# Layer-1 value projection moved to another PSUM bank and earlier in the step, with the ScalarE order of the layer-1 loop rearranged

A Trainium2 kernel in raw Bass, reviewed for correctness before it was run.

## The reference

~~~python
import numpy as np
import jax
import jax.numpy as jnp
def _softmax(x, axis=-1):
    return jax.nn.softmax(x, axis=axis)
def _gelu(x):
    return jax.nn.gelu(x, approximate=True)
def _silu(x):
    return jax.nn.silu(x)
def _sigmoid(x):
    return jax.nn.sigmoid(x)
def _layernorm(x, axis=-1, eps=1e-05):
    m = jnp.mean(x, axis=axis, keepdims=True)
    v = jnp.var(x, axis=axis, keepdims=True)
    return (x - m) / jnp.sqrt(v + eps)
def _scatter_add(tgt, idx, src, axis=0):
    return tgt.at[idx].add(src)
def _segment_sum(src, seg, n):
    return jax.ops.segment_sum(src, seg, n)
kernel_name = 'mk_early_fusion_d2_tok_img1024_r4_016a52'
def setup_inputs(seed: int=0):
    np.random.seed(seed)
    _w = jnp.asarray
    def _rec_inputs():
        import jax
        import jax.numpy as jnp
        _rk = jax.random.key(seed)
        x = -0.00016672 + 0.999947 * jax.random.normal(jax.random.fold_in(_rk, 1), (32, 3, 96, 96), jnp.float32)
        txt = 0.501581 + 0.625929 * jax.random.normal(jax.random.fold_in(_rk, 2), (32, 32, 256), jnp.float32)
        return (x, txt)
    x, txt = _rec_inputs()
    def _L0_tok_setup():
        import jax, jax.numpy as jnp
        import numpy as np
        key = jax.random.key(seed)
        kx, kw, kpos = jax.random.split(key, 3)
        B, C, H, W = (64, 3, 96, 96)
        p, dim = (16, 256)
        n_patches = H // p * (W // p)
        x = jax.random.normal(kx, (B, C, H, W), dtype=jnp.float32)
        w = jax.random.normal(kw, (dim, C * p * p), dtype=jnp.float32) * 0.02
        b = jnp.zeros((dim,), dtype=jnp.float32)
        cls_token = jnp.ones((dim,), dtype=jnp.float32)
        pos = jax.random.uniform(kpos, (n_patches + 1, dim), dtype=jnp.float32)
        return {'x': x, 'w': w, 'b': b, 'cls_token': cls_token, 'pos': pos, 'patch_size': p}
    _L0_tok_all = _L0_tok_setup()
    _L0_tok_in = {k: v for k, v in _L0_tok_all.items() if k in ('w', 'b', 'cls_token', 'pos')}
    del _L0_tok_all
    def _L0_attn_setup():
        import jax, jax.numpy as jnp
        import numpy as np
        B, S, D, H = (4, 512, 256, 16)
        DH = D // H
        key = jax.random.key(seed)
        ks = jax.random.split(key, 9)
        sc = 0.02
        return {'x': jax.random.normal(ks[0], (B, S, D), jnp.float32), 'WQ': jax.random.normal(ks[1], (D, D), jnp.float32) * sc, 'bQ': jax.random.normal(ks[2], (D,), jnp.float32) * sc, 'WK': jax.random.normal(ks[3], (D, D), jnp.float32) * sc, 'bK': jax.random.normal(ks[4], (D,), jnp.float32) * sc, 'WV': jax.random.normal(ks[5], (D, D), jnp.float32) * sc, 'bV': jax.random.normal(ks[6], (D,), jnp.float32) * sc, 'WO': jax.random.normal(ks[7], (DH, D), jnp.float32) * sc, 'bO': jax.random.normal(ks[8], (D,), jnp.float32) * sc}
    _L0_attn_all = _L0_attn_setup()
    _L0_attn_in = {k: v for k, v in _L0_attn_all.items() if k in ('WQ', 'bQ', 'WK', 'bK', 'WV', 'bV', 'WO', 'bO')}
    del _L0_attn_all
    def _L0_ffn_setup():
        import jax, jax.numpy as jnp
        import numpy as np
        B, S, D, H, E = (4, 512, 256, 512, 8)
        key = jax.random.key(seed)
        ks = jax.random.split(key, 8)
        scale = 0.02
        return {'x': jax.random.normal(ks[0], (B, S, D), dtype=jnp.float32), 'Wr': jax.random.normal(ks[1], (D, E), dtype=jnp.float32) * scale, 'br': jnp.zeros((E,), dtype=jnp.float32), 'W1': jax.random.normal(ks[2], (E, D, H), dtype=jnp.float32) * scale, 'b1': jnp.zeros((E, H), dtype=jnp.float32), 'W2': jax.random.normal(ks[3], (E, H, D), dtype=jnp.float32) * scale, 'b2': jnp.zeros((E, D), dtype=jnp.float32)}
    _L0_ffn_all = _L0_ffn_setup()
    _L0_ffn_in = {k: v for k, v in _L0_ffn_all.items() if k in ('Wr', 'br', 'W1', 'b1', 'W2', 'b2')}
    del _L0_ffn_all
    def _L1_attn_setup():
        import jax, jax.numpy as jnp
        import numpy as np
        D_MODEL = 256
        N_HEADS = 16
        D_HEAD = D_MODEL // N_HEADS
        key = jax.random.key(seed)
        ks = jax.random.split(key, 5)
        B, T = (4, 512)
        return {'x': jax.random.normal(ks[0], (B, T, D_MODEL), dtype=jnp.float32), 'c_attn_w': jax.random.normal(ks[1], (D_MODEL, 3 * D_MODEL), dtype=jnp.float32) * 0.02, 'c_attn_b': jax.random.normal(ks[2], (3 * D_MODEL,), dtype=jnp.float32) * 0.02, 'c_proj_w': jax.random.normal(ks[3], (D_MODEL, D_MODEL), dtype=jnp.float32) * 0.02, 'c_proj_b': jax.random.normal(ks[4], (D_MODEL,), dtype=jnp.float32) * 0.02}
    _L1_attn_all = _L1_attn_setup()
    _L1_attn_in = {k: v for k, v in _L1_attn_all.items() if k in ('c_attn_w', 'c_attn_b', 'c_proj_w', 'c_proj_b')}
    del _L1_attn_all
    def _L1_ffn_setup():
        import jax, jax.numpy as jnp
        import numpy as np
        B, S, D_MODEL, D_HIDDEN = (4, 512, 256, 1024)
        def act_quant(x):
            scale = 127.0 / jnp.clip(jnp.max(jnp.abs(x), axis=-1, keepdims=True), 1e-05)
            return jnp.clip(jnp.round(x * scale), -128, 127) / scale
        def weight_quant(w):
            scale = 1.0 / jnp.clip(jnp.mean(jnp.abs(w)), 1e-05)
            return jnp.clip(jnp.round(w * scale), -1, 1) / scale
        def bit_linear(x, w):
            xq = x + jax.lax.stop_gradient(act_quant(x) - x)
            wq = w + jax.lax.stop_gradient(weight_quant(w) - w)
            return jnp.einsum('bsd,hd->bsh', xq, wq)
        def depthwise_conv1d(x_bcl, w, b):
            y = jax.lax.conv_general_dilated(x_bcl, w, window_strides=(1,), padding=[(1, 1)], dimension_numbers=('NCH', 'OIH', 'NCH'), feature_group_count=x_bcl.shape[1])
            return y + b[None, :, None]
        key = jax.random.key(seed)
        ks = jax.random.split(key, 5)
        lim1 = 1.0 / np.sqrt(D_MODEL)
        lim2 = 1.0 / np.sqrt(D_HIDDEN)
        limc = 1.0 / np.sqrt(3.0)
        return {'x': jax.random.normal(ks[0], (B, S, D_MODEL), dtype=jnp.float32), 'w1': jax.random.uniform(ks[1], (D_HIDDEN, D_MODEL), jnp.float32, -lim1, lim1), 'conv_w': jax.random.uniform(ks[2], (D_HIDDEN, 1, 3), jnp.float32, -limc, limc), 'conv_b': jax.random.uniform(ks[3], (D_HIDDEN,), jnp.float32, -limc, limc), 'w2': jax.random.uniform(ks[4], (D_MODEL, D_HIDDEN), jnp.float32, -lim2, lim2)}
    _L1_ffn_all = _L1_ffn_setup()
    _L1_ffn_in = {k: v for k, v in _L1_ffn_all.items() if k in ('w1', 'conv_w', 'conv_b', 'w2')}
    del _L1_ffn_all
    return {'x': x, 'txt': txt, 'L0_tok_w': _L0_tok_in['w'], 'L0_tok_b': _L0_tok_in['b'], 'L0_tok_cls_token': _L0_tok_in['cls_token'], 'L0_tok_pos': _L0_tok_in['pos'], 'L0_attn_WQ': _L0_attn_in['WQ'], 'L0_attn_bQ': _L0_attn_in['bQ'], 'L0_attn_WK': _L0_attn_in['WK'], 'L0_attn_bK': _L0_attn_in['bK'], 'L0_attn_WV': _L0_attn_in['WV'], 'L0_attn_bV': _L0_attn_in['bV'], 'L0_attn_WO': _L0_attn_in['WO'], 'L0_attn_bO': _L0_attn_in['bO'], 'L0_ffn_Wr': _L0_ffn_in['Wr'], 'L0_ffn_br': _L0_ffn_in['br'], 'L0_ffn_W1': _L0_ffn_in['W1'], 'L0_ffn_b1': _L0_ffn_in['b1'], 'L0_ffn_W2': _L0_ffn_in['W2'], 'L0_ffn_b2': _L0_ffn_in['b2'], 'L1_attn_c_attn_w': _L1_attn_in['c_attn_w'], 'L1_attn_c_attn_b': _L1_attn_in['c_attn_b'], 'L1_attn_c_proj_w': _L1_attn_in['c_proj_w'], 'L1_attn_c_proj_b': _L1_attn_in['c_proj_b'], 'L1_ffn_w1': _L1_ffn_in['w1'], 'L1_ffn_conv_w': _L1_ffn_in['conv_w'], 'L1_ffn_conv_b': _L1_ffn_in['conv_b'], 'L1_ffn_w2': _L1_ffn_in['w2']}
def reference(x, txt, L0_tok_w, L0_tok_b, L0_tok_cls_token, L0_tok_pos, L0_attn_WQ, L0_attn_bQ, L0_attn_WK, L0_attn_bK, L0_attn_WV, L0_attn_bV, L0_attn_WO, L0_attn_bO, L0_ffn_Wr, L0_ffn_br, L0_ffn_W1, L0_ffn_b1, L0_ffn_W2, L0_ffn_b2, L1_attn_c_attn_w, L1_attn_c_attn_b, L1_attn_c_proj_w, L1_attn_c_proj_b, L1_ffn_w1, L1_ffn_conv_w, L1_ffn_conv_b, L1_ffn_w2):
    import jax
    import jax.numpy as jnp
    def _L0_tok_ref(x, w, b, cls_token, pos, patch_size):
        import jax, jax.numpy as jnp
        import numpy as np
        B, C, H, W = x.shape
        p = patch_size
        Hp, Wp = (H // p, W // p)
        dim = w.shape[0]
        patches = x.reshape(B, C, Hp, p, Wp, p).transpose(0, 2, 4, 1, 3, 5).reshape(B, Hp * Wp, C * p * p)
        tokens = jnp.einsum('bnf,df->bnd', patches, w) + b
        cls = jnp.broadcast_to(cls_token, (B, 1, dim))
        emb = jnp.concatenate([cls, tokens], axis=1)
        return emb + pos
    def _L0_attn_ref(x, WQ, bQ, WK, bK, WV, bV, WO, bO):
        import jax, jax.numpy as jnp
        import numpy as np
        B, S, D, H = (4, 512, 256, 16)
        DH = D // H
        b, s, d = x.shape
        h, dh = (H, DH)
        Q = (x @ WQ + bQ).reshape(b, s, h, dh).transpose(0, 2, 1, 3)
        K = (x @ WK + bK).reshape(b, s, h, dh).transpose(0, 2, 1, 3)
        V = (x @ WV + bV).reshape(b, s, h, dh).transpose(0, 2, 1, 3)
        scale = jnp.sqrt(jnp.float32(dh))
        scores = jnp.einsum('bhqd,bhkd->bhqk', Q, K) / scale
        causal = jnp.tril(jnp.ones((s, s), dtype=bool))
        scores = jnp.where(causal, scores, jnp.float32(-100000.0))
        A = jax.nn.softmax(scores, axis=-1)
        Z = jnp.einsum('bhqk,bhkd->bhqd', A, V)
        out = jnp.einsum('bhsd,de->bse', Z, WO) + jnp.float32(h) * bO
        return out
    def _L0_ffn_ref(x, Wr, br, W1, b1, W2, b2):
        import jax, jax.numpy as jnp
        import numpy as np
        B, S, D, H, E = (4, 512, 256, 512, 8)
        d = x.shape[-1]
        tokens = x.reshape(-1, d)
        logits = tokens @ Wr + br
        probs = jax.nn.softmax(logits, axis=-1)
        expert = jnp.argmax(probs, axis=-1)
        max_prob = jnp.take_along_axis(probs, expert[:, None], axis=-1)
        h = jax.nn.relu(jnp.einsum('td,edh->teh', tokens, W1) + b1[None])
        y = jnp.einsum('teh,ehd->ted', h, W2) + b2[None]
        out = jnp.take_along_axis(y, expert[:, None, None], axis=1)[:, 0, :]
        return (out * max_prob).reshape(x.shape)
    def _L1_attn_ref(x, c_attn_w, c_attn_b, c_proj_w, c_proj_b):
        import jax, jax.numpy as jnp
        import numpy as np
        D_MODEL = 256
        N_HEADS = 16
        D_HEAD = D_MODEL // N_HEADS
        B, T, D = x.shape
        H, Dh = (N_HEADS, D_HEAD)
        qkv = x @ c_attn_w + c_attn_b
        q, k, v = jnp.split(qkv, 3, axis=-1)
        q = q.reshape(B, T, H, Dh).transpose(0, 2, 1, 3)
        k = k.reshape(B, T, H, Dh).transpose(0, 2, 1, 3)
        v = v.reshape(B, T, H, Dh).transpose(0, 2, 1, 3)
        scale = Dh ** (-0.5)
        scores = jnp.einsum('bhqd,bhkd->bhqk', q, k) * scale
        causal = jnp.tril(jnp.ones((T, T), dtype=bool))
        scores = jnp.where(causal[None, None], scores, jnp.float32(-jnp.inf))
        weights = jax.nn.softmax(scores, axis=-1)
        out = jnp.einsum('bhqk,bhkd->bhqd', weights, v)
        out = out.transpose(0, 2, 1, 3).reshape(B, T, D)
        out = out @ c_proj_w + c_proj_b
        return out
    def _L1_ffn_ref(x, w1, conv_w, conv_b, w2):
        import jax, jax.numpy as jnp
        import numpy as np
        B, S, D_MODEL, D_HIDDEN = (4, 512, 256, 1024)
        def act_quant(x):
            scale = 127.0 / jnp.clip(jnp.max(jnp.abs(x), axis=-1, keepdims=True), 1e-05)
            return jnp.clip(jnp.round(x * scale), -128, 127) / scale
        def weight_quant(w):
            scale = 1.0 / jnp.clip(jnp.mean(jnp.abs(w)), 1e-05)
            return jnp.clip(jnp.round(w * scale), -1, 1) / scale
        def bit_linear(x, w):
            xq = x + jax.lax.stop_gradient(act_quant(x) - x)
            wq = w + jax.lax.stop_gradient(weight_quant(w) - w)
            return jnp.einsum('bsd,hd->bsh', xq, wq)
        def depthwise_conv1d(x_bcl, w, b):
            y = jax.lax.conv_general_dilated(x_bcl, w, window_strides=(1,), padding=[(1, 1)], dimension_numbers=('NCH', 'OIH', 'NCH'), feature_group_count=x_bcl.shape[1])
            return y + b[None, :, None]
        h = bit_linear(x, w1)
        h = depthwise_conv1d(h.transpose(0, 2, 1), conv_w, conv_b)
        h = h.transpose(0, 2, 1)
        h = jax.nn.silu(h)
        return bit_linear(h, w2)
    h = _L0_tok_ref(x, L0_tok_w, L0_tok_b, L0_tok_cls_token, L0_tok_pos, 16)
    h = jnp.concatenate([h, txt], axis=1)
    h = h + _L0_attn_ref(_layernorm(h, axis=-1), L0_attn_WQ, L0_attn_bQ, L0_attn_WK, L0_attn_bK, L0_attn_WV, L0_attn_bV, L0_attn_WO, L0_attn_bO)
    h = h + _L0_ffn_ref(_layernorm(h, axis=-1), L0_ffn_Wr, L0_ffn_br, L0_ffn_W1, L0_ffn_b1, L0_ffn_W2, L0_ffn_b2)
    h = h + _L1_attn_ref(_layernorm(h, axis=-1), L1_attn_c_attn_w, L1_attn_c_attn_b, L1_attn_c_proj_w, L1_attn_c_proj_b)
    h = h + _L1_ffn_ref(_layernorm(h, axis=-1), L1_ffn_w1, L1_ffn_conv_w, L1_ffn_conv_b, L1_ffn_w2)
    return h
_drawn_inputs = setup_inputs
def setup_inputs(seed=0):
    import zlib
    import numpy as np
    out = dict(_drawn_inputs(seed))
    spreads = {'L0_tok_b': (0.0, 0.1),
     'L0_tok_cls_token': (1.0, 0.2),
     'L0_ffn_br': (0.0, 0.3),
     'L0_ffn_b1': (0.0, 0.8),
     'L0_ffn_b2': (0.0, 0.342)}
    factors = {'L0_attn_WQ': 8.0,
     'L0_attn_bQ': 24.463,
     'L0_attn_WK': 8.0,
     'L0_attn_bK': 64.0,
     'L0_attn_bV': 6.384,
     'L0_ffn_W1': 2.751,
     'L1_attn_c_attn_b': 6.616}
    for name, (base, spread) in spreads.items():
        noise = np.random.default_rng([zlib.crc32(name.encode()), seed]).standard_normal(out[name].shape)
        drawn = base * np.exp(spread * noise) if base else spread * noise
        out[name] = jnp.asarray(drawn.astype(out[name].dtype))
    for name, factor in factors.items():
        out[name] = (out[name] * factor).astype(out[name].dtype)
    return out
~~~

## The kernel before

This version passed the check below.

Parts that the change does not touch are left out, as marked.

~~~python
from contextlib import ExitStack
import numpy as np
import concourse.bass as bass
from concourse import mybir
F32 = mybir.dt.float32
BF16 = mybir.dt.bfloat16
I32 = mybir.dt.int32
ALU = mybir.AluOpType
ACT = mybir.ActivationFunctionType
X = mybir.AxisListType.X
B, T, D = 32, 69, 256
IMG = 37
PAIRS = B // 2
H, DH = 16, 16
KC = D // 128
FEAT = 768
FC = FEAT // 128
HPB = 128 // DH
QG = 14
NG = 5
TP = NG * QG
SR = HPB * QG
AHEAD = 3
UNITS = 4
E, HID = 8, 512
HC = HID // 128
CAP = 2304
TILES = (B * T + E * 127) // 128
TPAIRS = (TILES + 1) // 2
ROWS = B * T
NO_LIST = E * CAP
HF = 1024
HFC = HF // 128
MASKED = -1e30
EPS = 1e-5
MAGIC = 1.5 * 2.0 ** 23
LAGS = 2
BANKS0 = dict(
    a=[("turn_o", 2), ("embed", 0), ("turn_x2", 2), ("logits", 2), ("turn_x", 0), ("rank", 2), ("k", 0)],
    b=[("project", 2), ("turn_e", 0), ("v", 0)],
    c=[("q", 0)],
    d=[("attend0", 1)],
    e=[("scores0", 1), ("scores2", 1)],
    f=[("scores1", 1), ("scores3", 1)],
    g=[("turn_p0", 1), ("turn_p1", 1), ("turn_p2", 1), ("turn_p3", 1)],
)
BANKS0["h"] = BANKS0["g"]
BANKS0["i"] = [("attend1", 1)]
BANKS1 = dict(
    BANKS0,
    a=[("turn_o", 2), ("turn_x", 0), ("k", 0), ("turn_x2", 2)],
    b=[("ffn_out", 4), ("project", 2), ("spread2", 3), ("v", 0)],
    c=[("q", 0), ("turn_max", 3), ("hidden0", 2), ("hidden3", 2)],
    d=[("attend0", 1), ("spread1", 2)],
    e=[("hidden1", 2)],
    f=[("hidden2", 2)],
)
HIDDEN_BANKS = "cefc"
GROUPS = [(0, 2), (2, 4), (4, 6), (6, 8)]
LAGS1 = 4
def live(s, lag, n):
    return not isinstance(s, int) or 0 <= s - lag < n
def reads(s, order, stage, done=False, n=PAIRS):
    at = [name for name, _ in order].index(stage) + (1 if done else 0)
    if not isinstance(s, int):
        return s * len(order) + sum((1 if k < at else 0) - lag for k, (_, lag) in enumerate(order))
    return sum(min(max(s - lag + (1 if k < at else 0), 0), n) for k, (_, lag) in enumerate(order))
def in_tiles(p, k):
    return not isinstance(p, int) or 2 * p + k < TILES
def wait(eng, sem, value):
    if not isinstance(value, int) or value > 0:
        eng.wait_ge(sem, value)
def steps(eng, n, lags, body):
# ... lines 74 to 92 left out
def program(nc, a, out):
    ctx = ExitStack()
    with ctx:
        def sb(name, shape, dt=F32):
            return ctx.enter_context(nc.sbuf_tensor(name, shape, dt))
        def sem(name):
            return ctx.enter_context(nc.semaphore(name))
        banks = {k: ctx.enter_context(nc.psum_tensor(f"bank_{k}", [128, 512], F32)) for k in "abcdefgh"}
# ... lines 101 to 103 left out
        rows = nc.dram_tensor("expert_rows", (ROWS + 1, D), F32, kind="Internal").ap()
        lists = nc.dram_tensor("expert_lists", (E * CAP + 128, 1), I32, kind="Internal").ap()
        results = nc.dram_tensor("expert_results", (TILES * 128, D), F32, kind="Internal").ap()
# ... lines 107 to 115 left out
        base, tok_bias = base_t[0:IMG, 0:D], base_t[0:IMG, D:2 * D]
        wqkv = sb("wqkv", [128, KC, 3 * D])
        wo0 = sb("wo0", [DH + 1, D])
        wo1 = sb("wo1", [128, KC, D])
        qk_bias = sb("qk_bias", [128, 2, 2, KC])
# ... lines 121 to 194 left out
        NW = HFC * 2 * TP
# ... lines 196 to 235 left out
        NAMES = ("h_made x_made x_turned q_made k_made v_made scores_made p_turned attended o_turned projected "
                 "x2_made x2_turned var1_made rstd1_made var2_made rstd2_made qbd_made v_ready q_ready "
                 "max_made diff_made prob_made o_made rden_made ln_chain").split()
        LS = [{n: sem(f"{n}_{l}") for n in NAMES} for l in range(2)]
        BS = [{k: sem(f"bank_{k}_read_{l}") for k in "abcdefghi"} for l in range(2)]
# ... lines 241 to 270 left out
        FN = ("quant_chain quantized diag1_made x2_turned_b spread1_made hidden_made conv_mid conv_prev conv_next tanh_made "
              "z_made zmax_made max_turned diag2_chain spread2_made z_rounded z_int ffn_made out_ready out_stored").split()
        F = {n: sem(f"ffn_{n}") for n in FN}
# ... lines 274 to 279 left out
        def _(sp):
# ... lines 281 to 295 left out
            sp.dma_start(v_bias[:, 1, :], a["bv1"].partition_broadcast(T)).then_inc(attn0_w_in, 16)
            sp.dma_start(wo0[0:DH, :], a["wo0"]).then_inc(attn0_w_in, 16)
            sp.dma_start(wo0[DH:DH + 1, :], a["bo0"].unsqueeze(0)).then_inc(attn0_w_in, 16)
            sp.dma_start(wr[:, :, :], a["wr"]).then_inc(attn0_w_in, 16)
            sp.dma_start(br[:, :], a["br"].partition_broadcast(T)).then_inc(attn0_w_in, 16)
# ... lines 301 to 313 left out
            def store_tokens(p):
                sp.wait_ge(LS[0]["x2_made"], 2 * p + 2)
                sp.dma_start(rows[bass.ds(2 * T * p, 2 * T), :].rearrange("(b t) d -> t b d", b=2),
                             x2[:]).then_inc(rows_stored, 16)
            with sp.Fori(0, PAIRS) as p:
                store_tokens(p)
# ... lines 320 to 322 left out
            sp.dma_start(patches[:, E * HID:E * (HID + D)], a["b2"].partition_broadcast(128)).then_inc(expert_w_in, 16)
            sp.wait_ge(LS[0]["v_made"], PAIRS)
            sp.dma_start(wqkv[:], a["wqkv1"]).then_inc(attn1_w_in, 16)
            def store_rows(p):
                sp.wait_ge(F["out_ready"], p + 1)
# ... lines 328 to 335 left out
        def _(pool):
            S = LS[0]
            nc.gpsimd.memset(values_t[:, :], 1.0).then_inc(clears_done, 1)
            nc.gpsimd.memset(xt[:, :, :, T:TP], 0.0).then_inc(clears_done, 1)
            nc.gpsimd.memset(zs[:, :, DH:DH + 1], float(H)).then_inc(clears_done, 1)
            nc.gpsimd.memset(seen[:, :], 0.0).then_inc(clears_done, 1)
            pool.wait_ge(consts_in, 48)
# ... lines 343 to 442 left out
        def _(act):
# ... lines 444 to 446 left out
            def softmax_exp(S, p, u):
                act.wait_ge(S["diff_made"], UNITS * p + u + 1)
                wait(act, S["p_turned"], UNITS * p + u - 1)
                act.activation(prob[u % 2][:], diff[u % 2][:], ACT.Exp, scale=DH ** -0.5).then_inc(S["prob_made"], 1)
            def move_pt(S, BK, p, u):
                act.wait_ge(S["p_turned"], UNITS * p + u + 1)
# ... lines 453 to 484 left out
            def move_k(S, BK, p, L):
# ... lines 486 to 491 left out
                ins.then_inc(BK["a"], 1)
            def normed(S, which, dst, p):
                act.wait_ge(S[("rstd1_made", "rstd2_made")[which]], 4 * p + 4)
                if which == 0:
# ... lines 496 to 579 left out
            act.wait_ge(attn1_w_in, 16 * 4)
            S, BK, order = LS[1], BS[1], BANKS1
            def middle_tap(p, g):
                j0, j1 = GROUPS[g]
                bank = HIDDEN_BANKS[g]
                act.wait_ge(BK[bank], reads(p + 2, order[bank], f"hidden{g}", done=True))
                wait(act, F["z_made"], p)
                for j in range(j0, j1):
                    act.activation(yc[:, j, :, 0:T], hs[:, j, :, 0:T], ACT.Identity, bias=conv[:, j, 3:4],
                                   scale=conv[:, j, 1:2]).then_inc(F["conv_mid"], 1)
            def round_z(p):
                act.wait_ge(BK["b"], reads(p + 3, order["b"], "spread2", done=True))
                act.activation(z[:, :, :, 0:T], z[:, :, :, 0:T], ACT.Identity,
                               bias=cf[:, CF.at("rounding")][:, 0:1]).then_inc(F["z_rounded"], 1)
                wait(act, F["z_rounded"], p + 1)
                wait(act, F["ffn_made"], p)
                act.activation(zb[:, :, :, 0:T], z[:, :, :, 0:T], ACT.Identity,
                               bias=cf[:, CF.at("rounding")][:, 1:2]).then_inc(F["z_int"], 1)
            def body1(s):
                if live(s, 0, PAIRS):
                    wait(act, y_gathered, 32 * s + 32)
                    for b in range(2):
                        ins = act.activation(yg[:, b, :], yg[:, b, :], ACT.Copy, scale=gate[:, bass.ds(2 * s + b, 1)])
                    ins.then_inc(y_gated, 1)
                if live(s, 2, PAIRS):
                    move_ot(S, BK, s - 2, 1)
                if live(s, 1, PAIRS):
                    softmax_exp(S, s - 1, 0)
                    move_pt(S, BK, s - 1, 0)
                    softmax_exp(S, s - 1, 1)
                if live(s, 3, PAIRS):
                    middle_tap(s - 3, 3)
                if live(s, 1, PAIRS):
                    move_pt(S, BK, s - 1, 1)
                    softmax_exp(S, s - 1, 2)
                if live(s, 0, PAIRS):
                    normed(S, 0, xn, s)
                if live(s, 3, PAIRS):
                    p = s - 3
                    wait(act, F["conv_next"], HFC * (p + 1))
                    wait(act, F["z_int"], p)
                    act.activation(z[:, :, :, 0:T], yc[:, :, :, 0:T], ACT.Tanh, scale=0.5).then_inc(F["tanh_made"], 1)
                if live(s, 0, PAIRS):
                    move_xt(S, BK, s)
                if live(s, 1, PAIRS):
                    move_pt(S, BK, s - 1, 2)
                if live(s, 0, PAIRS):
                    move_q(S, BK, s, 1)
                if live(s, 1, PAIRS):
                    softmax_exp(S, s - 1, 3)
                if live(s, 2, PAIRS):
                    normed(S, 1, x2, s - 2)
                if live(s, 1, PAIRS):
                    move_pt(S, BK, s - 1, 3)
                if live(s, 0, PAIRS):
                    move_k(S, BK, s, 1)
                if live(s, 2, PAIRS):
                    p = s - 2
                    act.wait_ge(S["x2_turned"], p + 1)
                    wait(act, F["hidden_made"], len(GROUPS) * p)
                    act.activation(x2tb[:, :, :, 0:T],
                                   banks["a"][:].bitcast(BF16)[:, 0:KC * 2 * TP].rearrange("p (c b t) -> p c b t", c=KC, b=2)[:, :, :, 0:T],
                                   ACT.Copy).then_inc(BK["a"], 1)
                    act.wait_ge(F["spread1_made"], p + 1)
                    wait(act, BK["c"], reads(s - 1, order["c"], "hidden3", done=True))
                    act.activation(s1b[:], spread_cols[0].rearrange("p (b t) -> p b t", b=2), ACT.Copy).then_inc(BK["d"], 1)
                if live(s, 2, PAIRS):
                    middle_tap(s - 2, 0)
                if live(s, 3, PAIRS):
                    round_z(s - 3)
                if live(s, 2, PAIRS):
                    middle_tap(s - 2, 1)
                    middle_tap(s - 2, 2)
            steps(act, PAIRS, LAGS1, body1)
        @block.vector
        def _(dve):
            S, BK, order = LS[0], BS[0], BANKS0
            dve.wait_ge(consts_in, 48)
            dve.wait_ge(clears_done, 4)
# ... lines 659 to 661 left out
            dve.wait_ge(attn0_w_in, 16 * 8)
            def norms_before(s, which, order=(("x2", 2), ("x", 0))):
                return reads(s, order, ("x", "x2")[which], done=True)
            def softmax_shift(S, BK, p, u):
                bank = "ef"[u % 2]
                dve.wait_ge(S["scores_made"], UNITS * p + u + 1)
                sc = banks[bank][0:SR, 0:NG * T].rearrange("r (g k) -> r g k", g=NG)
                dve.tensor_reduce(rowmax[:, u % 2, :], sc, X, ALU.max).then_inc(S["max_made"], 1)
                wait(dve, S["prob_made"], UNITS * p + u - 1)
# ... lines 671 to 683 left out
            def attend_out(S, BK, p, b, L):
                dve.wait_ge(S["attended"], UNITS * p + 2 * b + 2)
                o = heads_out[b][:, 0:H * (DH + 1)].rearrange("t (h d) -> t h d", h=H)
                dve.reciprocal(rden[:, b, :], o[:, :, DH]).then_inc(S["rden_made"], 1)
                wait(dve, S["o_turned"], p)
                dve.wait_ge(S["rden_made"], 2 * p + b + 1)
                dve.tensor_tensor(on[:, b, :].rearrange("t (h d) -> t h d", h=H), o[:, :, 0:DH],
                                  rden[:, b, :].unsqueeze(2).broadcast_to([T, H, DH]), ALU.mult).then_inc(BK["di"[b]], 1)
                if L == 0:
                    dve.wait_ge(BK["di"[b]], p + 1)
                    dve.tensor_reduce(zs[:, b, 0:DH], on[:, b, :].rearrange("t (h d) -> t d h", h=H),
                                      X, ALU.add).then_inc(S["o_made"], 1)
            def move_v(S, BK, p, L):
                dve.wait_ge(S["v_made"], p + 1)
                wait(dve, S["attended"], UNITS * p)
                dve.tensor_tensor(
                    vv[:, :, :, 0:DH], banks["b"][0:T, :].rearrange("t (b h d) -> t b h d", b=2, h=H),
                    v_bias[:, L, :].rearrange("t (h d) -> t h d", h=H).unsqueeze(1).broadcast_to([T, 2, H, DH]),
                    ALU.add).then_inc(BK["b"], 1)
            def body(s):
                if live(s, 1, PAIRS):
                    softmax_shift(S, BK, s - 1, 0)
                    softmax_shift(S, BK, s - 1, 1)
                if live(s, 2, PAIRS):
                    p = s - 2
                    dve.wait_ge(S["projected"], p + 1)
                    hp = h[:, bass.ds(2 * p, 2), :]
                    dve.tensor_tensor(hp, banks["b"][0:T, :].rearrange("t (b d) -> t b d", b=2), hp,
                                      ALU.add).then_inc(BK["b"], 1)
                    dve.wait_ge(BK["b"], reads(s, order["b"], "project", done=True))
                    moments(S, 1, row_of, p, norms_before(s, 1))
                if live(s, 1, PAIRS):
                    softmax_shift(S, BK, s - 1, 2)
                if live(s, 0, PAIRS):
# ... lines 718 to 761 left out
                if live(s, 0, PAIRS):
                    move_v(S, BK, s, 0)
            steps(dve, PAIRS, LAGS, body)
            c = Chain(dve, table_chain, 0, 22)
# ... lines 766 to 828 left out
            def scale_hidden(p, g):
# ... lines 830 to 834 left out
                dve.tensor_tensor(
                    hs[:, j0:j1, :, 0:T],
                    banks[bank][:, 0:(j1 - j0) * 2 * TP].rearrange("p (j b t) -> p j b t", b=2, t=TP)[:, :, :, 0:T],
                    s1b[:].unsqueeze(1).broadcast_to([128, j1 - j0, 2, T]), ALU.mult).then_inc(BK[bank], 1)
            def outer_taps(p, g):
                for j in range(*GROUPS[g]):
# ... lines 841 to 847 left out
            NORMS = (("x", 0), ("x2", 2))
            def body1(s):
# ... lines 850 to 853 left out
                if live(s, 4, PAIRS):
# ... lines 855 to 859 left out
                    ins.then_inc(BK["b"], 1)
                    dve.wait_ge(BK["b"], reads(s, order["b"], "ffn_out", done=True))
                    carry_wait(dve).then_inc(F["out_ready"], 1)
                if live(s, 3, PAIRS):
# ... lines 864 to 877 left out
                if live(s, 2, PAIRS):
# ... lines 879 to 882 left out
                    dve.tensor_tensor(hp, banks["b"][0:T, :].rearrange("t (b d) -> t b d", b=2), hp,
                                      ALU.add).then_inc(BK["b"], 1)
                    dve.wait_ge(BK["b"], reads(s, order["b"], "project", done=True))
                    moments(S, 1, row_of, p, norms_before(s, 1, NORMS))
                if live(s, 3, PAIRS):
# ... lines 888 to 898 left out
                if live(s, 2, PAIRS):
                    c = Chain(dve, F["quant_chain"], s - 2, 6)
                    dve.wait_ge(S["x2_made"], 2 * (s - 2) + 2)
                    c.put(dve.tensor_reduce(am[:, 0, :], x2[:], X, ALU.max, apply_absolute_value=True))
                if live(s, 3, PAIRS):
                    c3 = Chain(dve, F["diag2_chain"], s - 3, 5)
# ... lines 905 to 924 left out
                if c:
                    c.written()
                    for b in range(2):
                        ins = dve.tensor_scalar(x2[:, b, :], x2[:, b, :], qs[:, 0, b:b + 1], MAGIC, ALU.mult, ALU.add)
                    c.put(ins)
                if c3:
                    c3.written()
                    wait(dve, F["spread2_made"], s - 3)
                    c3.put(dve.tensor_tensor(diag[:, 1], ident[0:T, 0:T].unsqueeze(1).broadcast_to([T, 2, T]),
                                             qs[:, 2, :].unsqueeze(2).broadcast_to([T, 2, T]), ALU.mult))
                    c3.put(dve.tensor_scalar(qs[:, 3, :], am[:, 1, :], f_mean[0:T, 1:2], 1.0 / 254.0, ALU.mult, ALU.mult))
                if c:
                    p = s - 2
                    c.written()
                    wait(dve, S["x2_turned"], p)
                    dve.tensor_scalar(xq[:], x2[:], -MAGIC, 127.0, ALU.add, ALU.min).then_inc(F["quantized"], 1)
                    c(dve.tensor_scalar(qs[:, 1, :], am[:, 0, :], f_mean[0:T, 0:1], 1.0 / 127.0, ALU.mult, ALU.mult))
                    wait(dve, F["spread1_made"], p)
                    dve.tensor_tensor(diag[:, 0], ident[0:T, 0:T].unsqueeze(1).broadcast_to([T, 2, T]),
                                      qs[:, 1, :].unsqueeze(2).broadcast_to([T, 2, T]), ALU.mult).then_inc(F["diag1_made"], 1)
                    c.end()
                if c3:
                    c3.end()
                if live(s, 1, PAIRS):
                    attend_out(S, BK, s - 1, 1, 1)
                if live(s, 3, PAIRS):
                    p = s - 3
                    dve.wait_ge(F["spread2_made"], p + 1)
                    dve.tensor_tensor(z[:, :, :, 0:T], z[:, :, :, 0:T],
                                      spread_cols[1].rearrange("p (b t) -> p b t", b=2).unsqueeze(1).broadcast_to([128, HFC, 2, T]),
                                      ALU.mult).then_inc(BK["b"], 1)
                if live(s, 2, PAIRS):
                    scale_hidden(s - 2, 0)
                    scale_hidden(s - 2, 1)
                    outer_taps(s - 2, 0)
                    scale_hidden(s - 2, 2)
                if live(s, 0, PAIRS):
                    move_v(S, BK, s, 1)
            steps(dve, PAIRS, LAGS1, body1)
        @block.tensor
        def _(pe):
            mm = nc.tensor.matmul
            S, BK, order = LS[0], BS[0], BANKS0
            pe.wait_ge(consts_in, 48)
            pe.wait_ge(embed_w_in, 16 * 4)
            pe.wait_ge(attn0_w_in, 16 * 8)
            pe.wait_ge(clears_done, 4)
            def bank_free(BK, order, s, bank, stage):
                wait(pe, BK[bank], reads(s, order[bank], stage))
            def bank_moved(BK, order, s, bank, stage):
                pe.wait_ge(BK[bank], reads(s, order[bank], stage, done=True))
            def scores(S, BK, order, s, p, u):
                b, m, bank = u // 2, u % 2, "ef"[u % 2]
                pe.wait_ge(S["qbd_made"], UNITS * p + u + 1)
                if u == 0:
                    bank_moved(BK, order, s - 1, "a", "k")
                wait(pe, S["diff_made"], UNITS * p + u - 1)
                if S is LS[1] and u < 2:
                    bank_free(BK, order, s, bank, f"hidden{u + 1}")
                sc = banks[bank][0:SR, :]
                for g in range(NG):
                    mm(sc[:, g * T:(g + 1) * T], qbd[u % 2][:, g, :, :].rearrange("p h q -> p (h q)"),
                       kt[:, m, b, 0:T], start=True, stop=False)
                    ins = mm(sc[:, g * T:(g + 1) * T], cb[0:QG, CB.at("query_of_row")],
                             cb[0:QG, CB.at("mask")][:, g * T:(g + 1) * T], start=False, stop=True)
                ins.then_inc(S["scores_made"], 1)
            def turn_p(S, BK, order, s, p, u):
                pe.wait_ge(S["prob_made"], UNITS * p + u + 1)
                for g in range(NG):
                    bank, at = ("g", g) if g < 4 else ("h", 0)
                    if g in (0, 4):
                        bank_free(BK, order, s, bank, f"turn_p{u}")
                    ins = nc.tensor.transpose(banks[bank][0:T, at * SR:(at + 1) * SR], prob[u % 2][:, g, :],
                                              ident[0:SR, 0:SR])
                ins.then_inc(S["p_turned"], 1)
            def attend(S, BK, order, s, p, u):
                b, half = u // 2, u % 2
                bank_moved(BK, order, s, "g", f"turn_p{u}")
                bank_moved(BK, order, s, "h", f"turn_p{u}")
                if u == 0:
                    bank_moved(BK, order, s - 1, "b", "v")
                if half == 0:
                    bank_free(BK, order, s, "di"[b], f"attend{b}")
                for i in range(HPB):
                    hd = half * HPB + i
                    first = (b * H + hd) * (DH + 1)
                    ins = mm(heads_out[b][:, hd * (DH + 1):(hd + 1 + AHEAD) * (DH + 1)],
                             pt[u % 2][:, i, :, :].rearrange("k g q -> k (g q)")[:, 0:T],
                             values_t[:, first:first + (1 + AHEAD) * (DH + 1)], start=True, stop=True)
                ins.then_inc(S["attended"], 1)
            def turn_rows(dst_bank, src):
                for b in range(2):
                    for c in range(KC):
                        at = (c * 2 + b) * T
                        ins = nc.tensor.transpose(banks[dst_bank][:, at:at + T], src[:, b, c * 128:(c + 1) * 128],
                                                  ident[0:T, 0:T])
                return ins
            def queries_or_keys(S, BK, order, s, kind):
                bank, stage = (("c", "q"), ("a", "k"))[kind]
                bank_free(BK, order, s, bank, stage)
                for m in range(KC):
                    for c in range(KC):
                        ins = mm(banks[bank][:, m * 2 * TP:(m + 1) * 2 * TP],
                                 wqkv[:, c, kind * D + m * 128:kind * D + (m + 1) * 128],
                                 xt[:, c, :, :].rearrange("p b t -> p (b t)"), start=c == 0, stop=c == KC - 1)
                ins.then_inc(S[("q_made", "k_made")[kind]], 1)
            def values(S, BK, order, s):
                bank_free(BK, order, s, "b", "v")
                for b in range(2):
                    for c in range(KC):
                        ins = mm(banks["b"][0:T, b * D:(b + 1) * D], xt[:, c, b, 0:T], wqkv[:, c, 2 * D:3 * D],
                                 start=c == 0, stop=c == KC - 1)
                ins.then_inc(S["v_made"], 1)
            def body(s):
                if live(s, 1, PAIRS):
                    scores(S, BK, order, s, s - 1, 0)
                if live(s, 2, PAIRS):
                    p = s - 2
                    bank_free(BK, order, s, "a", "turn_o")
                    pe.wait_ge(S["o_made"], 2 * p + 2)
                    for b in range(2):
                        ins = nc.tensor.transpose(banks["a"][0:DH + 1, b * T:(b + 1) * T], zs[:, b, :], ident[0:T, 0:T])
                    ins.then_inc(S["o_turned"], 1)
                if live(s, 1, PAIRS):
                    scores(S, BK, order, s, s - 1, 1)
                if live(s, 2, PAIRS):
                    bank_moved(BK, order, s, "a", "turn_o")
                    bank_free(BK, order, s, "b", "project")
                    for b in range(2):
                        ins = mm(banks["b"][0:T, b * D:(b + 1) * D], ot[0:DH + 1, 0, b, 0:T], wo0[:], start=True, stop=True)
                    ins.then_inc(S["projected"], 1)
                if live(s, 0, PAIRS):
                    pe.wait_ge(patches_in, 16 * s + 16)
                    bank_free(BK, order, s, "a", "embed")
                    for m in range(KC):
                        for c in range(FC):
                            ins = mm(banks["a"][:, m * 2 * IMG:(m + 1) * 2 * IMG], w_tok[:, c, m * 128:(m + 1) * 128],
                                     patch_v[:, bass.ds(s, 1), c, :].rearrange("p n t -> p (n t)"),
                                     start=c == 0, stop=c == FC - 1)
# ... lines 1064 to 1067 left out
                if live(s, 0, PAIRS):
                    bank_moved(BK, order, s, "a", "embed")
                    bank_free(BK, order, s, "b", "turn_e")
                    mm(banks["b"][:, 0:1], cb[:, CB.at("ones")], cb[:, CB.at("ones")][:, 0:1], start=True, stop=True)
                    for b in range(2):
                        for c in range(KC):
# ... lines 1074 to 1083 left out
                if live(s, 2, PAIRS):
                    pe.wait_ge(S["x2_made"], 2 * (s - 2) + 2)
                    bank_free(BK, order, s, "a", "turn_x2")
                    turn_rows("a", x2).then_inc(S["x2_turned"], 1)
                if live(s, 1, PAIRS):
                    attend(S, BK, order, s, s - 1, 2)
                    turn_p(S, BK, order, s, s - 1, 3)
                if live(s, 2, PAIRS):
                    bank_moved(BK, order, s, "a", "turn_x2")
                    for b in range(2):
                        for c in range(KC):
                            ins = mm(banks["a"][0:T, b * E:(b + 1) * E], x2t[:, c, b, 0:T], wr[:, c, :],
                                     start=c == 0, stop=c == KC - 1)
                    ins.then_inc(logits_made, 1)
                if live(s, 0, PAIRS):
                    bank_free(BK, order, s, "a", "turn_x")
                    pe.wait_ge(S["x_made"], 2 * s + 2)
                    turn_rows("a", xn).then_inc(S["x_turned"], 1)
# ... lines 1102 to 1106 left out
                if live(s, 2, PAIRS):
# ... lines 1108 to 1117 left out
                    mm(rank(1), every, oh(0), start=False, stop=False)
                    mm(rank(1), every, seen[:], start=False, stop=True).then_inc(ranked, 1)
                if live(s, 0, PAIRS):
                    queries_or_keys(S, BK, order, s, 1)
                    values(S, BK, order, s)
            steps(pe, PAIRS, LAGS, body)
            pe.wait_ge(slots_made, PAIRS)
            mm(banks["a"][:, 0:E], cb[0:T, CB.at("ones")], seen[:], start=True, stop=True).then_inc(counted, 1)
            pe.wait_ge(ffn_abs_made, 2)
            bank_free(BK, order, PAIRS + LAGS, "b", "project")
            mm(banks["b"][:, 0:2], ones, f_abs[:], start=True, stop=True).then_inc(ffn_abs_added, 1)
            pe.wait_ge(expert_w_in, 16 * 4)
            pe.wait_ge(tables_made, 1)
# ... lines 1131 to 1187 left out
            def hidden_group(p, g, s):
                if g == 0:
                    bank_moved(BK, order, s, "a", "turn_x2")
                (j0, j1), bank = GROUPS[g], HIDDEN_BANKS[g]
                bank_free(BK, order, s, bank, f"hidden{g}")
                if bank in "ef" and live(s, 1, PAIRS):
                    pe.wait_ge(S["diff_made"], UNITS * (s - 1) + 2 + g)
                for j in range(j0, j1):
                    for c in range(KC):
                        ins = mm(banks[bank][:, (j - j0) * 2 * TP:(j - j0 + 1) * 2 * TP], f1[:, c, j * 128:(j + 1) * 128],
                                 x2tb[:, c, :, :].rearrange("p b t -> p (b t)"), start=c == 0, stop=c == KC - 1)
                ins.then_inc(F["hidden_made"], 1)
            def body1(s):
                if live(s, 1, PAIRS):
                    scores(S, BK, order, s, s - 1, 0)
                if live(s, 2, PAIRS):
                    p = s - 2
                    bank_free(BK, order, s, "a", "turn_o")
                    for b in range(2):
                        pe.wait_ge(BK["di"[b]], reads(s - 1, order["di"[b]], f"attend{b}", done=True))
# ... lines 1208 to 1210 left out
                if live(s, 4, PAIRS):
                    p = s - 4
                    pe.wait_ge(F["z_int"], p + 1)
                    bank_free(BK, order, s, "b", "ffn_out")
                    for b in range(2):
                        for j in range(HFC):
                            ins = mm(banks["b"][0:T, b * D:(b + 1) * D], zb[:, j, b, 0:T], f2[:, j, :],
                                     start=j == 0, stop=j == HFC - 1)
                    ins.then_inc(F["ffn_made"], 1)
# ... lines 1220 to 1222 left out
                if live(s, 2, PAIRS):
                    bank_moved(BK, order, s, "a", "turn_o")
                    bank_free(BK, order, s, "b", "project")
                    for b in range(2):
                        for c in range(KC):
                            ins = mm(banks["b"][0:T, b * D:(b + 1) * D], ot[:, c, b, 0:T], wo1[:, c, :],
                                     start=c == 0, stop=c == KC - 1)
                    ins.then_inc(S["projected"], 1)
# ... lines 1231 to 1234 left out
                if live(s, 0, PAIRS):
                    bank_free(BK, order, s, "a", "turn_x")
                    pe.wait_ge(S["x_made"], 2 * s + 2)
                    turn_rows("a", xn).then_inc(S["x_turned"], 1)
# ... lines 1239 to 1241 left out
                if live(s, 0, PAIRS):
                    bank_moved(BK, order, s, "a", "turn_x")
                    queries_or_keys(S, BK, order, s, 0)
                if live(s, 1, PAIRS):
                    attend(S, BK, order, s, s - 1, 2)
                    turn_p(S, BK, order, s, s - 1, 3)
                if live(s, 3, PAIRS):
                    p = s - 3
                    pe.wait_ge(F["zmax_made"], p + 1)
                    bank_free(BK, order, s, "c", "turn_max")
                    for b in range(2):
                        ins = nc.tensor.transpose(turned_max[:, b, :], zmax[:, b, :], ident)
                    ins.then_inc(F["max_turned"], 1)
                if live(s, 0, PAIRS):
                    queries_or_keys(S, BK, order, s, 1)
                if live(s, 1, PAIRS):
                    attend(S, BK, order, s, s - 1, 3)
                if live(s, 3, PAIRS):
                    p = s - 3
                    pe.wait_ge(F["diag2_chain"], 5 * p + 4)
                    bank_free(BK, order, s, "b", "spread2")
                    spread(spread_cols[1], diag[:, 1]).then_inc(F["spread2_made"], 1)
                if live(s, 2, PAIRS):
                    p = s - 2
                    pe.wait_ge(F["quantized"], p + 1)
                    bank_free(BK, order, s, "a", "turn_x2")
                    at = banks["a"][:].bitcast(BF16)
                    for b in range(2):
                        for c in range(KC):
                            o = (c * 2 + b) * TP
                            ins = nc.tensor.transpose(at[:, o:o + T], xq[:, b, c * 128:(c + 1) * 128],
                                                      cb[0:T, CB.at("ident")][:, 0:T])
                    ins.then_inc(S["x2_turned"], 1)
                if live(s, 2, PAIRS):
                    p = s - 2
                    pe.wait_ge(F["diag1_made"], p + 1)
                    bank_free(BK, order, s, "d", "spread1")
                    spread(spread_cols[0], diag[:, 0]).then_inc(F["spread1_made"], 1)
                if live(s, 2, PAIRS):
                    hidden_group(s - 2, 0, s)
                    hidden_group(s - 2, 1, s)
                    hidden_group(s - 2, 2, s)
                if live(s, 0, PAIRS):
                    values(S, BK, order, s)
                if live(s, 2, PAIRS):
                    hidden_group(s - 2, 3, s)
            steps(pe, PAIRS, LAGS1, body1)
class Columns:
    def __init__(self, **parts):
        self.parts = {k: np.asarray(v, np.float32) for k, v in parts.items()}
        self.width, self.where = 0, {}
        for k, v in self.parts.items():
            self.where[k] = slice(self.width, self.width + v.shape[1])
            self.width += v.shape[1]
    def at(self, name):
        return self.where[name]
    def tile(self):
        t = np.zeros((128, self.width), np.float32)
        for k, v in self.parts.items():
# ... lines 1301 to 1305 left out
CF = Columns(
    ident=np.eye(128),
    ones=np.ones((128, 128)),
    head_mask=_p[:, None] // DH == np.arange(HPB)[None, :],
    minus_half=np.full((128, 2), -0.5),
    minus_one=np.full((128, 2), -1.0),
    eps=np.full((128, 2), EPS),
    rounding=np.tile(np.array([[MAGIC, -MAGIC]]), (128, 1)),
# ... lines 1314 to 1319 left out
CB = Columns(
    query_of_row=_r[:, None] == np.tile(_r, HPB)[None, :],
# ... lines 1322 to 1327 left out
def laid_out(x):
# ... lines 1329 to 1336 left out
    return {
        "consts_f32": CF.tile(),
        "consts_bf16": CB.tile().astype(mybir.dt.np(BF16)),
# ... lines 1340 to 1365 left out
def kernel(**inputs):
# ... lines 1367 to 1370 left out
    aps = {k[3:]: nc.dram_tensor(k, v.shape, mybir.dt.from_np(v.dtype), kind="ExternalInput").ap()
           for k, v in arrays.items()}
    out = nc.dram_tensor("out", (B, T, D), F32, kind="ExternalOutput").ap()
# ... lines 1374 to 1377 left out
~~~

## The change

In layer 1 the value projection leaves PSUM bank `b`, which it shared with the FFN output, the output projection and the second spread, and goes to bank `g` behind the four probability transposes. With that dependency gone, `values` on TensorE and `move_v` on VectorE run earlier in each step instead of behind the FFN hidden groups. On ScalarE the softmax and first-norm work goes ahead of the last middle tap, and the second norm goes ahead of `move_q`, so that the attention and quantisation chains start sooner. Layer 0 keeps its values in bank `b` through `VALUE_BANK`.

~~~diff
--- before.py
+++ after.py
@@ -48,14 +48,16 @@
 BANKS0["i"] = [("attend1", 1)]
 BANKS1 = dict(
     BANKS0,
     a=[("turn_o", 2), ("turn_x", 0), ("k", 0), ("turn_x2", 2)],
-    b=[("ffn_out", 4), ("project", 2), ("spread2", 3), ("v", 0)],
+    b=[("ffn_out", 4), ("project", 2), ("spread2", 3)],
     c=[("q", 0), ("turn_max", 3), ("hidden0", 2), ("hidden3", 2)],
     d=[("attend0", 1), ("spread1", 2)],
+    g=BANKS0["g"] + [("v", 0)],
     e=[("hidden1", 2)],
     f=[("hidden2", 2)],
 )
+VALUE_BANK = "bg"
 HIDDEN_BANKS = "cefc"
 GROUPS = [(0, 2), (2, 4), (4, 6), (6, 8)]
 LAGS1 = 4
 def live(s, lag, n):
@@ -606,15 +608,15 @@
                 if live(s, 1, PAIRS):
                     softmax_exp(S, s - 1, 0)
                     move_pt(S, BK, s - 1, 0)
                     softmax_exp(S, s - 1, 1)
+                if live(s, 1, PAIRS):
+                    move_pt(S, BK, s - 1, 1)
+                    softmax_exp(S, s - 1, 2)
+                if live(s, 0, PAIRS):
+                    normed(S, 0, xn, s)
                 if live(s, 3, PAIRS):
                     middle_tap(s - 3, 3)
-                if live(s, 1, PAIRS):
-                    move_pt(S, BK, s - 1, 1)
-                    softmax_exp(S, s - 1, 2)
-                if live(s, 0, PAIRS):
-                    normed(S, 0, xn, s)
                 if live(s, 3, PAIRS):
                     p = s - 3
                     wait(act, F["conv_next"], HFC * (p + 1))
                     wait(act, F["z_int"], p)
@@ -622,14 +624,14 @@
                 if live(s, 0, PAIRS):
                     move_xt(S, BK, s)
                 if live(s, 1, PAIRS):
                     move_pt(S, BK, s - 1, 2)
+                if live(s, 2, PAIRS):
+                    normed(S, 1, x2, s - 2)
                 if live(s, 0, PAIRS):
                     move_q(S, BK, s, 1)
                 if live(s, 1, PAIRS):
                     softmax_exp(S, s - 1, 3)
-                if live(s, 2, PAIRS):
-                    normed(S, 1, x2, s - 2)
                 if live(s, 1, PAIRS):
                     move_pt(S, BK, s - 1, 3)
                 if live(s, 0, PAIRS):
                     move_k(S, BK, s, 1)
@@ -696,11 +698,11 @@
             def move_v(S, BK, p, L):
                 dve.wait_ge(S["v_made"], p + 1)
                 wait(dve, S["attended"], UNITS * p)
                 dve.tensor_tensor(
-                    vv[:, :, :, 0:DH], banks["b"][0:T, :].rearrange("t (b h d) -> t b h d", b=2, h=H),
+                    vv[:, :, :, 0:DH], banks[VALUE_BANK[L]][0:T, :].rearrange("t (b h d) -> t b h d", b=2, h=H),
                     v_bias[:, L, :].rearrange("t (h d) -> t h d", h=H).unsqueeze(1).broadcast_to([T, 2, H, DH]),
-                    ALU.add).then_inc(BK["b"], 1)
+                    ALU.add).then_inc(BK[VALUE_BANK[L]], 1)
             def body(s):
                 if live(s, 1, PAIRS):
                     softmax_shift(S, BK, s - 1, 0)
                     softmax_shift(S, BK, s - 1, 1)
@@ -944,8 +946,10 @@
                                       qs[:, 1, :].unsqueeze(2).broadcast_to([T, 2, T]), ALU.mult).then_inc(F["diag1_made"], 1)
                     c.end()
                 if c3:
                     c3.end()
+                if live(s, 0, PAIRS):
+                    move_v(S, BK, s, 1)
                 if live(s, 1, PAIRS):
                     attend_out(S, BK, s - 1, 1, 1)
                 if live(s, 3, PAIRS):
                     p = s - 3
@@ -957,10 +961,8 @@
                     scale_hidden(s - 2, 0)
                     scale_hidden(s - 2, 1)
                     outer_taps(s - 2, 0)
                     scale_hidden(s - 2, 2)
-                if live(s, 0, PAIRS):
-                    move_v(S, BK, s, 1)
             steps(dve, PAIRS, LAGS1, body1)
         @block.tensor
         def _(pe):
             mm = nc.tensor.matmul
@@ -1001,9 +1003,9 @@
                 b, half = u // 2, u % 2
                 bank_moved(BK, order, s, "g", f"turn_p{u}")
                 bank_moved(BK, order, s, "h", f"turn_p{u}")
                 if u == 0:
-                    bank_moved(BK, order, s - 1, "b", "v")
+                    bank_moved(BK, order, s - 1, VALUE_BANK[LS.index(S)], "v")
                 if half == 0:
                     bank_free(BK, order, s, "di"[b], f"attend{b}")
                 for i in range(HPB):
                     hd = half * HPB + i
@@ -1028,12 +1030,13 @@
                                  wqkv[:, c, kind * D + m * 128:kind * D + (m + 1) * 128],
                                  xt[:, c, :, :].rearrange("p b t -> p (b t)"), start=c == 0, stop=c == KC - 1)
                 ins.then_inc(S[("q_made", "k_made")[kind]], 1)
             def values(S, BK, order, s):
-                bank_free(BK, order, s, "b", "v")
+                bank = VALUE_BANK[LS.index(S)]
+                bank_free(BK, order, s, bank, "v")
                 for b in range(2):
                     for c in range(KC):
-                        ins = mm(banks["b"][0:T, b * D:(b + 1) * D], xt[:, c, b, 0:T], wqkv[:, c, 2 * D:3 * D],
+                        ins = mm(banks[bank][0:T, b * D:(b + 1) * D], xt[:, c, b, 0:T], wqkv[:, c, 2 * D:3 * D],
                                  start=c == 0, stop=c == KC - 1)
                 ins.then_inc(S["v_made"], 1)
             def body(s):
                 if live(s, 1, PAIRS):
@@ -1255,8 +1258,10 @@
                 if live(s, 0, PAIRS):
                     queries_or_keys(S, BK, order, s, 1)
                 if live(s, 1, PAIRS):
                     attend(S, BK, order, s, s - 1, 3)
+                if live(s, 0, PAIRS):
+                    values(S, BK, order, s)
                 if live(s, 3, PAIRS):
                     p = s - 3
                     pe.wait_ge(F["diag2_chain"], 5 * p + 4)
                     bank_free(BK, order, s, "b", "spread2")
@@ -1280,10 +1285,8 @@
                 if live(s, 2, PAIRS):
                     hidden_group(s - 2, 0, s)
                     hidden_group(s - 2, 1, s)
                     hidden_group(s - 2, 2, s)
-                if live(s, 0, PAIRS):
-                    values(S, BK, order, s)
                 if live(s, 2, PAIRS):
                     hidden_group(s - 2, 3, s)
             steps(pe, PAIRS, LAGS1, body1)
 class Columns:
~~~

## The check

The check is the build for the chip, then a run in the instruction-level simulator with its race detector on. The run must end, and the outputs must be finite and agree with the reference within bounds. The ways it can end:

A. it passes
B. a data race: two accesses to the same memory (SBUF, PSUM or DRAM) that nothing orders, a PSUM bank conflict among them
C. a semaphore race: a wait that different increments can meet, or an increment or clear that is not ordered with a wait and can change what the wait sees
D. deadlock or hang: instructions wait on each other for ever, whether the build finds the cycle, the simulator stops, or the run times out
E. NaN or inf turns up in an output or on the way
F. wrong values: finite, but they differ from the reference by more than the check allows
G. a read of memory that was never written or still holds another tile's data, or an access out of bounds
H. the build refuses the kernel: no space, an operand or instruction that the hardware rules do not allow, or a check of the builder such as low-precision accumulation
I. the chip stops the program with an error

## The review, before the run

**Bank `g` counts.** The new order is `turn_p0..3` at lag 1, then `v` at lag 0.
- TensorE issues `turn_p(s-1,3)`, `attend(s-1,3)`, then `values(s)`, which matches the list.
- Before `values(s)`, `reads(s, g, "v")` is 4s + s = 5s. After `move_v` the count is 5s+1.
- At step s+1, `turn_p0` waits for 4s + (s+1) = 5s+1.
- `attend` with u=0 at step s waits for 5s-3 (`turn_p0` moved) and 5(s-1)+1 (`v` moved). Both are consistent.
- At the edges, s=0 waits for 0. At s=16, `turn_p0` waits for 4·15+16 = 76 = 5·15+1.
- The symbolic branch uses length 5 and gives the same numbers.
- `dict(BANKS0, g=BANKS0["g"] + [("v", 0)])` builds a new list, so `h` and layer 0 keep four entries.

**Two engines on one semaphore.** ScalarE (`move_pt`) and VectorE (`move_v`) both raise `BK["g"]`. Each increment follows a TensorE write that waited for the full earlier count, so they cannot overtake each other. Banks `c` and `d` already mix readers this way. The same waits keep ScalarE, VectorE and TensorE from touching bank `g` together.

**Contents of bank `g`.** The transposes use 4·112 = 448 columns, and `values` uses all 512 on 69 partitions. `heads_out[1]` reaches 19·17 = 323 columns and cannot fit beside the transposes, so it is not in `g`. `values` writes every column that `move_v` reads. Each half opens with `start=c == 0` and closes before the next, so the cleared PSUM written-bits do no harm.

**First use in layer 1.** `values(0)` now writes `g` at s=0, not s=1. Its input comes through the layer-1 norm of rows gathered from the expert results. ScalarE and VectorE finish their expert work before that norm, so any expert-phase read of `g` is ordered before the write.

**Bank `b`.** The order `ffn_out`, `project`, `spread2` matches TensorE. The VectorE and `round_z` waits recompute from the list. Ordering does not rest on the old late `move_v` but on explicit waits that the change leaves as they were: `bank_free(... f"hidden{u + 1}")` for `e` and `f`, and the lists of `c` and `d`.

**`values_t` and `xt`.** `move_v(s)` waits for `v_made` s+1 and `attended` 4s. Both follow `attend(s-1,3)`, so pair s-1 no longer reads `values_t`. `values` is still the last reader of `xt` and precedes the next `turn_x` on TensorE.

**VectorE blocking at `move_v`.** TensorE reaches `values(s)` without needing `attend_out(s-1,1)`, the spread-2 multiply or the `scale_hidden` calls of pair s-2. Among its needs, `zmax_made`, `move_q` and `move_pt` 3 come earlier or from ScalarE, so this likely adds no cycle.

**`LS.index(S)`.** It compares dictionaries of distinct semaphores, so layer 1 resolves to 1. A wrong index would raise at `order["b"]`.

**ScalarE order, the least trusted place.** `middle_tap(s - 3, 3)` now follows `softmax_exp(..., 2)` and `normed(S, 0, xn, s)`.
- If VectorE ran the group-3 outer taps before `softmax_shift` 2 or the first moments, each engine would wait for the other.
- Those VectorE lines are not shown. `NORMS` puts the first moments before the project block, and a second lag-3 block follows that block. Both suggest the group-3 taps come late, but do not prove it.
- The earlier `normed(S, 1, x2, s - 2)` needs `rstd2_made`. Its VectorE moments follow `project` and do not need `move_q` or the fourth exponential. A cycle would need the engine producing `rstd2_made` to place it after work that waits for `move_q(s)`, which is also not shown.
- Buffer reuse stays ordered: `conv_mid` keeps its increment order, and `diff` and `prob` have their own waits.

**Numerics.** The arithmetic is unchanged.

A 0.70, B 0.06, C 0.03, D 0.15, E 0.01, F 0.02, G 0.01, H 0.015, I 0.005

Forecast: A

## The result

The version passed the check.

## Which parts matter

Each of these was run through the same check:

- the change without its part at lines 610 to 617 (from `if live(s, 3, PAIRS):`) of the kernel before: passed the check
- the change without its part at lines 700 to 948 (from `vv[:, :, :, 0:DH], banks["b"][0:T, :].rearrange("t (b h d) -> t b h d"`) of the kernel before: deadlocked ("DeadlockException: Deadlock detected! / simulate(): machine quiescent with 26 timeline(s) still parked — deadlock: /   core 0 I-1471: parked on SemWait { wait: SyncWait { sync_type: semaphore, id: 151, ant_name: Some("p_turned_1"), wait_mode: sem_ge_imm, wait_value: Some(1), wait_reg: None }, receive_overhead_ns: 8 }")

## Why

**The count on bank `g`.** In layer 1 the list is `g=BANKS0["g"] + [("v", 0)]`: four transposes at lag 1, then `v` at lag 0. TensorE issues them in that order.
- Before `values(s)`, `bank_free(BK, order, s, bank, "v")` asks for 4s + s = 5s reads. That covers all four moves of pair s-1 and every earlier `move_v`.
- `move_v` then raises the count to 5s+1, which is what the next step's `turn_p0` needs: 4s + (s+1).
- At s=16 the clipped form gives 4·15 + 16 = 76, so the drain agrees.

These waits also keep the three engines apart in the bank: TensorE writes only after the last reader has counted, and each reader waits for its producer.

**What the left-out part shows.** Lines 700 to 948 hold the new bank in `move_v` and its early call. The deletion of the late call lies past line 948, so by those numbers that run has no layer-1 `move_v` at all.

In code order, TensorE runs `values` at s=0, and at s=1 `turn_p` for pair 0, u=0, needs 0 + 1 = 1 read on `g`. Nothing supplies it. ScalarE at s=1 passes `softmax_exp(S, s - 1, 0)` and reaches `move_pt(S, BK, s - 1, 0)`, which waits for `UNITS * p + u + 1` = 1 on `p_turned`. The message parks exactly on `p_turned_1` with value 1. So ScalarE waits for TensorE, and TensorE for a VectorE increment that never comes.

Had the late call stayed with bank `b`, it would have raised the wrong semaphore, with the same wait unmet (not run). The run does not separate the bank name from the missing call.

**Bank `b`.** The entry `("v", 0)` had to leave the list. Had it stayed, `project` at s=2 would ask for 0 + 0 + 0 + 2 = 2 reads that nobody makes (not run).

**The early `move_v`.** It waits for `v_made` s+1 and `attended` 4s. TensorE reaches `values` after `attend(S, BK, order, s, s - 1, 3)`, so `values_t` is no longer read for pair s-1. Before `values`, TensorE needs nothing that the shown VectorE code places after `move_v`: `attend_out(s-1,1)`, the spread-2 multiply and this step's `scale_hidden` are needed later. A `move_v` ahead of the fourth `softmax_shift` would close a cycle, because `values` stands behind `attend` with u=3 (not run).

**The accumulation bits.** `values` fills all 512 columns of the bank. By the PSUM page of the Trainium skill, a starting matmul clears the bits of its whole bank in the partition quadrants it writes. Each half runs `c` to its end before the other opens, so no open sum is lost. Swapping the `b` and `c` loops would break that (not run).

**The choice of `g`.** The full-bank write needs a bank with no other live data. The transposes take 4·112 = 448 columns and are consumed first. `heads_out[1]` spans up to 323 columns, so it cannot stand beside them in `g`.

**ScalarE order.** The run without lines 610 to 617 passed, and so did the full change. Both positions of `middle_tap(s - 3, 3)` are free of a cycle, and that move is not what holds the version together.

**Not settled.** The earlier `normed(S, 1, x2, s - 2)` was never run alone. The expert phase's use of bank `g` and the placement of several VectorE blocks lie in lines left out; there only the pass itself speaks.

## On a chip

The pass says nothing about whether the new order is faster on a chip; nothing shown bears on that. Bank `g` now has two reading engines, and the Trainium skill's PSUM page says that the chip does not arbitrate collisions, so safety rests on the semaphore waits in the code, whose increments, where the code is shown, sit on the engine instructions themselves.

## The review in hindsight

The forecast was right. The step that decided it was the count on bank `g`: "Before `values(s)`, `reads(s, g, "v")` is 4s + s = 5s. After `move_v` the count is 5s+1", matched against the next `turn_p0`. The run with the `move_v` part left out agrees with the same arithmetic from the other side: without `move_v`'s increments on `g`, `turn_p0` at s=1 asks for 1 that never comes, and the machine stopped with `p_turned_1` unmet.

The deadlock search on VectorE was also sound. It named some of what TensorE needs before `values(s)` and found none of that behind `move_v` in the lines shown.

The place trusted least, the ScalarE order around `middle_tap(s - 3, 3)`, turned out harmless in both positions. The review said openly that the deciding VectorE lines were not shown, and gave a deadlock 0.15 in all. That is a fair price. No step in it is contradicted by a run.

## What to carry to other kernels

When a stage moves to another PSUM bank under a counted-reads scheme, check these places together: the stage's entry in the lists of the old and the new bank, the producer's bank and wait, the reader's bank, the semaphore that the reader raises, and each later wait that names the stage (here the one in `attend`). Work the count out for the first steps and for the drain; here the run without the reader's part deadlocked. When a consumer moves earlier on its engine, list everything its producer needs first and make sure none of it now stands behind the consumer.
